# Scaling and high-half rounding of the first eight weight units moved from the Scalar engine to GpSimd

A Trainium2 kernel in raw Bass, reviewed for correctness before it was run.

## The reference

~~~python
import numpy as np
import jax
import jax.numpy as jnp
def _softmax(x, axis=-1):
    return jax.nn.softmax(x, axis=axis)
def _gelu(x):
    return jax.nn.gelu(x, approximate=True)
def _silu(x):
    return jax.nn.silu(x)
def _sigmoid(x):
    return jax.nn.sigmoid(x)
def _layernorm(x, axis=-1, eps=1e-05):
    m = jnp.mean(x, axis=axis, keepdims=True)
    v = jnp.var(x, axis=axis, keepdims=True)
    return (x - m) / jnp.sqrt(v + eps)
def _scatter_add(tgt, idx, src, axis=0):
    return tgt.at[idx].add(src)
def _segment_sum(src, seg, n):
    return jax.ops.segment_sum(src, seg, n)
kernel_name = 'mk_gnn_preln_d2_gnn_r8_89271d'
def setup_inputs(seed: int=0):
    np.random.seed(seed)
    _w = jnp.asarray
    def _rec_inputs():
        import jax
        import jax.numpy as jnp
        _gk = jax.random.key(seed)
        x = -8.776e-05 + 1 * jax.random.normal(jax.random.fold_in(_gk, 1), (1250, 512), jnp.float32)
        src = jax.random.randint(jax.random.fold_in(_gk, 2), (20000,), 0, 1250, jnp.int32)
        dst = jax.random.randint(jax.random.fold_in(_gk, 3), (20000,), 0, 1250, jnp.int32)
        _o = jnp.argsort(dst, stable=True)
        src = src[_o]
        dst = dst[_o]
        return (x, src, dst)
    x, src, dst = _rec_inputs()
    def _L0_gnn_setup():
        import jax, jax.numpy as jnp
        import numpy as np
        N_NODES = 1250
        IN_F = 512
        OUT_F = 512
        N_EDGES = 20000
        GRID_SIZE = 5
        SPLINE_ORDER = 3
        ALPHA = 0.2
        def _grid():
            step = 2.0 / GRID_SIZE
            return jnp.arange(-SPLINE_ORDER, GRID_SIZE + SPLINE_ORDER + 1, dtype=jnp.float32) * step - 1.0
        def _b_splines(x, grid):
            x = x[..., None]
            bases = ((x >= grid[:-1]) & (x < grid[1:])).astype(x.dtype)
            for p in range(1, SPLINE_ORDER + 1):
                left = (x - grid[:-(p + 1)]) / (grid[p:-1] - grid[:-(p + 1)]) * bases[..., :-1]
                right = (grid[p + 1:] - x) / (grid[p + 1:] - grid[1:-p]) * bases[..., 1:]
                bases = left + right
            return bases
        key = jax.random.key(seed)
        k1, k2, k3, k4, k5, k6 = jax.random.split(key, 6)
        h = jax.random.normal(k1, (N_NODES, IN_F), dtype=jnp.float32)
        edge_index = jax.random.randint(k2, (2, N_EDGES), 0, N_NODES, dtype=jnp.int64)
        xav = float(np.sqrt(2.0 / (IN_F + OUT_F))) * 1.414
        W = jax.random.normal(k3, (IN_F, OUT_F), dtype=jnp.float32) * xav
        a = jax.random.normal(k4, (2 * OUT_F, 1), dtype=jnp.float32) * float(np.sqrt(2.0 / (2 * OUT_F + 1)))
        base_w = jax.random.normal(k5, (OUT_F, IN_F), dtype=jnp.float32) * xav
        n_coef = GRID_SIZE + SPLINE_ORDER
        spline_w = jax.random.normal(k6, (OUT_F, IN_F, n_coef), dtype=jnp.float32) * 0.1
        return {'h': h, 'W': W, 'a': a, 'base_w': base_w, 'spline_w': spline_w, 'edge_index': edge_index}
    _L0_gnn_all = _L0_gnn_setup()
    _L0_gnn_in = {k: v for k, v in _L0_gnn_all.items() if k in ('W', 'a', 'base_w', 'spline_w')}
    del _L0_gnn_all
    def _L1_gnn_setup():
        import jax, jax.numpy as jnp
        import numpy as np
        BN_EPS = 1e-05
        N_NODES, N_EDGES, D, N_LAYERS = (6250, 50000, 512, 3)
        key = jax.random.key(seed)
        k_x, k_e, k_w = jax.random.split(key, 3)
        x = jax.random.normal(k_x, (N_NODES, D), dtype=jnp.float32)
        edge_index = jax.random.randint(k_e, (2, N_EDGES), 0, N_NODES, dtype=jnp.int64)
        W = jax.random.normal(k_w, (N_LAYERS, D, D), dtype=jnp.float32) * (1.0 / np.sqrt(D))
        b = jnp.zeros((N_LAYERS, D), dtype=jnp.float32)
        gamma = jnp.ones((N_LAYERS, D), dtype=jnp.float32)
        beta = jnp.zeros((N_LAYERS, D), dtype=jnp.float32)
        return {'x': x, 'edge_index': edge_index, 'W': W, 'b': b, 'gamma': gamma, 'beta': beta}
    _L1_gnn_all = _L1_gnn_setup()
    _L1_gnn_in = {k: v for k, v in _L1_gnn_all.items() if k in ('W', 'b', 'gamma', 'beta')}
    del _L1_gnn_all
    return {'x': x, 'src': src, 'dst': dst, 'L0_gnn_W': _L0_gnn_in['W'], 'L0_gnn_a': _L0_gnn_in['a'], 'L0_gnn_base_w': _L0_gnn_in['base_w'], 'L0_gnn_spline_w': _L0_gnn_in['spline_w'], 'L1_gnn_W': _L1_gnn_in['W'], 'L1_gnn_b': _L1_gnn_in['b'], 'L1_gnn_gamma': _L1_gnn_in['gamma'], 'L1_gnn_beta': _L1_gnn_in['beta']}
def reference(x, src, dst, L0_gnn_W, L0_gnn_a, L0_gnn_base_w, L0_gnn_spline_w, L1_gnn_W, L1_gnn_b, L1_gnn_gamma, L1_gnn_beta):
    import jax
    import jax.numpy as jnp
    def _L0_gnn_ref(h, W, a, base_w, spline_w, edge_index):
        import jax, jax.numpy as jnp
        import numpy as np
        N_NODES = 1250
        IN_F = 512
        OUT_F = 512
        N_EDGES = 20000
        GRID_SIZE = 5
        SPLINE_ORDER = 3
        ALPHA = 0.2
        def _grid():
            step = 2.0 / GRID_SIZE
            return jnp.arange(-SPLINE_ORDER, GRID_SIZE + SPLINE_ORDER + 1, dtype=jnp.float32) * step - 1.0
        def _b_splines(x, grid):
            x = x[..., None]
            bases = ((x >= grid[:-1]) & (x < grid[1:])).astype(x.dtype)
            for p in range(1, SPLINE_ORDER + 1):
                left = (x - grid[:-(p + 1)]) / (grid[p:-1] - grid[:-(p + 1)]) * bases[..., :-1]
                right = (grid[p + 1:] - x) / (grid[p + 1:] - grid[1:-p]) * bases[..., 1:]
                bases = left + right
            return bases
        HW = h @ W
        row, col = (edge_index[0], edge_index[1])
        s = HW @ a[:OUT_F, 0]
        t = HW @ a[OUT_F:, 0]
        e = jax.nn.leaky_relu(s[row] + t[col], negative_slope=ALPHA)
        m = jax.ops.segment_max(e, row, num_segments=N_NODES)
        ex = jnp.exp(e - m[row])
        den = jax.ops.segment_sum(ex, row, num_segments=N_NODES)
        att = ex / den[row]
        agg = jax.ops.segment_sum(att[:, None] * h[col], row, num_segments=N_NODES)
        grid = _grid()
        basis = _b_splines(agg, grid)
        out = jax.nn.silu(agg) @ base_w.T + jnp.einsum('nip,oip->no', basis, spline_w)
        return out
    def _L1_gnn_ref(x, W, b, gamma, beta, edge_index):
        import jax, jax.numpy as jnp
        import numpy as np
        BN_EPS = 1e-05
        N_NODES, N_EDGES, D, N_LAYERS = (6250, 50000, 512, 3)
        N = x.shape[0]
        loops = jnp.arange(N, dtype=edge_index.dtype)
        src = jnp.concatenate([edge_index[0], loops])
        dst = jnp.concatenate([edge_index[1], loops])
        deg = jax.ops.segment_sum(jnp.ones(src.shape, jnp.float32), dst, num_segments=N)
        dinv = jax.lax.rsqrt(deg)
        norm = dinv[src] * dinv[dst]
        for l in range(W.shape[0]):
            h = x @ W[l].T
            agg = jax.ops.segment_sum(h[src] * norm[:, None], dst, num_segments=N) + b[l]
            mean = jnp.mean(agg, axis=0)
            var = jnp.mean((agg - mean) ** 2, axis=0)
            xn = (agg - mean) * jax.lax.rsqrt(var + BN_EPS)
            x = jax.nn.relu(gamma[l] * xn + beta[l])
        return x
    edge_index = jnp.stack([src, dst])
    h = jnp.maximum(_layernorm(x, axis=-1), 0.0)
    x = x + _L0_gnn_ref(h, L0_gnn_W, L0_gnn_a, L0_gnn_base_w, L0_gnn_spline_w, edge_index)
    h = jnp.maximum(_layernorm(x, axis=-1), 0.0)
    x = x + _L1_gnn_ref(h, L1_gnn_W, L1_gnn_b, L1_gnn_gamma, L1_gnn_beta, edge_index)
    return x
_drawn_inputs = setup_inputs
def setup_inputs(seed=0):
    import zlib
    import numpy as np
    out = dict(_drawn_inputs(seed))
    spreads = {'L1_gnn_b': (0.0, 0.1), 'L1_gnn_gamma': (1.0, 0.2), 'L1_gnn_beta': (0.0, 0.1)}
    factors = {}
    for name, (base, spread) in spreads.items():
        noise = np.random.default_rng([zlib.crc32(name.encode()), seed]).standard_normal(out[name].shape)
        drawn = base * np.exp(spread * noise) if base else spread * noise
        out[name] = jnp.asarray(drawn.astype(out[name].dtype))
    for name, factor in factors.items():
        out[name] = (out[name] * factor).astype(out[name].dtype)
    return out
~~~

## The kernel before

This version passed the check below.

Parts that the change does not touch are left out, as marked.

~~~python
from contextlib import ExitStack
import concourse.bass as bass
from concourse import mybir
F32 = mybir.dt.float32
F32R = mybir.dt.float32r
F16 = mybir.dt.float16
BF16 = mybir.dt.bfloat16
I32 = mybir.dt.int32
ALU = mybir.AluOpType
ACT = mybir.ActivationFunctionType
AX = mybir.AxisListType.X
P = 128
N = 1250
D = 512
E = 20000
LAYERS = 3
NT = -(-N // P)
NP = NT * P
DC = D // P
NG = 3
G = 418
NGP = NG * G
TAIL = N - (NT - 1) * P
LASTG = N - (NG - 1) * G
STRIP = 4
FINE = 32
KS = 5
WIN = P // FINE
STRIPS = NP // STRIP
THR = STRIPS + 2
VIS = 16
GROUPS = STRIPS // VIS
MOV = NT * STRIP
PER_BANK = VIS // 2
SLOT_SETS = ((0, 4 * VIS), (4 * VIS, STRIPS))
SUB = 16
STEPS = NP // SUB
WIDE = NT * SUB
CHUNKS = KS * P // WIN
EP = CHUNKS * P
NO_NODE = 4096
FAN = 4
BUFS = 3
LOTS = CHUNKS // VIS
SPL = 8
KB = SPL + 1
BLK = DC * D
INV_STEP = 2.5
LEAK = 0.2
BEND = 1 - LEAK
EPS = 1e-5
PAIR = 2
UNITS = KB * DC // PAIR
HALVES = DC // PAIR
TWINS = SPL // 2
TURNS = TWINS * HALVES
RING = 6
EARLY = 2
EXS = 4
YB = 4
SQUARE_BLOCKS = KB
FIRST_TILES = 5
V_STATS = {1: (0, 1), 2: (2,), 5: (5, 6), 6: (7, 8)}
V_DONE = {2: (0, 3), 7: (5, 9)}
S_STATS = {0: 4, 6: 9}
VECTORS_AT = {1: (0, 1), 2: (2, 3)}
VECTORS_OUT, BOUND_AT = 3, 4
BOUND = 1.02
ORDER, ORDER_SUM, ORDER_FLAG = 3, 5, 6
ROOTS_A, ROOTS_B = 2, 8
SCALES_A, SCALES_B = 4, 10
TURN_AT = (5, 6, 8, 9, 11, 12, 14, 15, 16, 17)
COLS = 4
ROW_AT, ST_AT, WA_AT, NORM_AT = 256, 384, 448, 460
ROUND_AT = 2
GROUP_TILES = ((0, 2), (2, 4), (4, 6), (6, 8), (8, 10))
OUT_AFTER = {3: 0, 5: 1, 7: 2}
ROWS_AT = (11, 17)
SCALE_STEP, SQUARES_STEP = 6, 4
WEIGHTS_AT = {7: 0, 8: 1}
AGG_NEEDED = (2, 4, 5)
DEG_AT = 256
SLOTS = 2
ERING = 3
HALF = 2 * P
WEIGHT_SCALE = 4096.0
LATE = 8
LATE_TURN = (0, 1, 1, 2, 2, 3, 3, 4, 5, 6)
XH_FREE = 9
XL_FREE = 14
LN_TILES = ((0, 6), (6, 10))
MEAN_BANKS = (4, 5, 0)
PIECES = [(c, 0, N) for c in range(DC - 1)] + [(DC - 1, g * G, min((g + 1) * G, N)) for g in range(NG)]
VAR_BANKS = (6, 1)
SUM_BANK = (7, 4, 4)
def build(nc, x, xT, src_flat, dst_flat, WT, a_c, wk, gwT, gvec, outT):
    c16_dram = nc.dram_tensor("c16_scratch", (P, NT, NP), F16, kind="Internal").ap()
    dv_dram = nc.dram_tensor("dv_scratch", (NP,), F32, kind="Internal").ap()
    with ExitStack() as ctx:
        def sem(name):
            return ctx.enter_context(nc.semaphore(name))
        base = 16512
        used = {}
        def at(name, col, shape, dt):
            size = 1
            for s in shape:
                size *= s
            size = size * (2 if dt in (F16, BF16) else 4)
            used[name] = (col, col + -(-size // 4))
            return nc.alloc_sbuf_tensor_at(name, [P, *shape], dt, offset=base + 4 * col)
        Z1, Z2, Z3, Z4, Z5 = 0, 12800, 31232, 36352, 50432
        AT = at("AT", Z1, [SLOTS, 2, NT, HALF], F16)
        SHIFTED = at("SHIFTED", Z1 + 5120, [NP], F32)
        OMW = at("OMW", Z1, [2, VIS, WIDE], F16)
        C16 = at("C16", Z1 + 6400, [NT, NP], F16)
        Wt = at("Wt", Z1, [DC, D], F32)
        hT = at("hT", Z1 + 2048, [2, DC, P], F32)
        wcol = at("wcol", Z1 + 3072, [DC, COLS], F32)
        wjunk = at("wjunk", Z1 + 3104, [DC], F32)
# ... lines 120 to 124 left out
        JST = at("JST", Z1 + 4096, [2, D], F16)
        BF = at("BF", Z1 + 4608, [KS, THR], F16)
# ... lines 127 to 130 left out
        XT = at("XT", Z1, [DC, NGP], F32)
        LNS = at("LNS", Z1 + 5024, [NP], F32)
# ... lines 133 to 135 left out
        GWH = at("GWH", Z2, [DC, D], F32R)
        XH = at("XH", Z2 + 2048, [DC, NP], F32R)
        XL = at("XL", Z2 + 7168, [DC, NP], F32R)
        GSQ = at("GSQ", Z2 + 16384, [BLK], F16)
        GSQ1 = at("GSQ1", Z2 + 12288, [BLK], F16)
        GWf = at("GWf", Z4 + 11520, [DC, D], F32)
        GWL = at("GWL", Z2 + 16384, [DC, D], F32R)
        hx = at("hx", Z3, [NT, D], F32)
        EX = at("EX", Z4 + 2560, [ERING, NP], F32)
        MSK = at("MSK", Z4 + 2560, [ERING, 2 * NP], F16)
        HL = at("HL", Z4 + 6400, [2, 2, NP], F16)
        AGG = at("AGG", Z3, [DC, NGP], F32)
        Z = at("Z", Z3, [DC, NGP], F32)
        hH = at("hH", Z4, [NT, D], F16)
        hL = at("hL", Z4 + 11520, [NT, D], F16)
        OR = at("OR", Z4 + 5120, [BUFS, VIS, P], F16)
        OM = at("OM", Z4 + 8192, [BUFS, VIS, MOV], F16)
# ... lines 153 to 157 left out
        JSD = at("JSD", Z4 + 8960, [P], F32)
        UC = PAIR * G
# ... lines 160 to 165 left out
        BHL = at("BHL", Z1 + 6400, [RING, 2, PAIR, G], F16)
# ... lines 167 to 169 left out
        YH = at("YH", Z4 + 3400, [NT, D], F16)
        YL = at("YL", Z4 + 5960, [NT, D], F16)
# ... lines 172 to 195 left out
        near = small("near", [NT])
        wsc = small("wsc", [4])
        dvc = small("dvc", [NT])
        gpar = small("gpar", [3, LAYERS, DC])
# ... lines 200 to 227 left out
        LOW = at("LOW", dvb_at, [NP], F32)
# ... lines 229 to 236 left out
        bank = ctx.enter_context(nc.psum_tensor("bank", [P, 8, 512], F32))
# ... lines 238 to 324 left out
        sumsq_done = sem("sumsq_done")
        wscale_set = sem("wscale_set")
        wk_high = sem("wk_high")
        wk_low = sem("wk_low")
        c16_out = sem("c16_out")
        c16_in = sem("c16_in")
# ... lines 331 to 401 left out
        def twin(n):
            return n // TURNS, TWINS - 1 - n % TURNS // HALVES, n % HALVES
        def weights(u):
            return WK0[:, u, :, :] if u < 2 else WKh[:, u - 2, :, :]
        def raw_weights(u):
            return WKf[:, u // 2, u % 2 * (BLK // 2):(u % 2 + 1) * (BLK // 2)]
        def ks(i):
# ... lines 409 to 421 left out
        def _(sp):
# ... lines 423 to 453 left out
                if l > 0:
                    sp.wait_ge(gw_low, l)
                    sp.wait_ge(gw_squares, l)
                sp.dma_start(GWf[:, :, :], gwT[l].rearrange("(c p) o -> p c o", p=P)).then_inc(gw_in, 16)
                if l == 0:
                    sp.wait_ge(dvc_set, 1)
                    with nc.allow_non_contiguous_dma(reason="a column of each tile of nodes"):
                        sp.dma_start(bass.AP(dv_dram.tensor, 0, [[1, P], [P, NT]]), dvc[:, :]).then_inc(dv_out, 16)
                    sp.wait_ge(dv_out, 16)
                    sp.dma_start(dvb[:, :], bass.AP(dv_dram.tensor, 0, [[0, P], [1, NP]])).then_inc(dvb_set, 16)
                    sp.wait_ge(k_used, NG * UNITS + RING)
                    sp.wait_ge(c16_out, 16 * NT)
                    sp.dma_start(C16[:, :, :], c16_dram).then_inc(c16_in, 16)
            for i, (c, n0, n1) in enumerate(PIECES):
                sp.wait_ge(out_set, i + 1)
                sp.dma_start(outT[c * P:(c + 1) * P, n0:n1], Z[:, c, n0:n1]).then_inc(stored, 16)
            sp.wait_ge(stored, 16 * len(PIECES))
        @block.gpsimd
        def _(pool):
            nc.gpsimd.memset(hx[:, NT - 1, :], 0.0).then_inc(pads_set, 1)
            nc.gpsimd.iota(thr[:, :], pattern=[[STRIP, THR]], base=0, channel_multiplier=0,
                           allow_small_or_imprecise_dtypes=True)
            nc.gpsimd.iota(chunk[:, :], pattern=[[P, KS]], base=0, channel_multiplier=1,
                           allow_small_or_imprecise_dtypes=True)
            nc.gpsimd.iota(negs[:, :], pattern=[[-STRIP, STRIPS]], base=0, channel_multiplier=0,
                           allow_small_or_imprecise_dtypes=True)
            nc.gpsimd.iota(iota[:, :], pattern=[[1, WIDE]], base=0, channel_multiplier=0,
                           allow_small_or_imprecise_dtypes=True)
            nc.gpsimd.iota(koff[:, :], pattern=[[WIDE, STEPS]], base=0, channel_multiplier=0,
                           allow_small_or_imprecise_dtypes=True).then_inc(consts_set, 1)
            nc.gpsimd.memset(ident[:, :], 0.0)
            pool.drain()
            nc.gpsimd.affine_select(out=ident[:, :], in_=ident[:, :], compare_op=ALU.not_equal, fill=1.0, base=0,
                                    pattern=[[-1, P]], channel_multiplier=1)
            pool.drain()
            nc.gpsimd.tensor_copy(ident16[:, :], ident[:, :]).then_inc(consts_set, 1)
            for t in range(NT):
                pool.wait_ge(h_high, t + 1)
                nc.gpsimd.tensor_tensor(hL[:, t, :], hx[:, t, :], hH[:, t, :], ALU.subtract).then_inc(h_low, 1)
            pool.wait_ge(agg_unit, DC * len(GROUP_TILES))
            nc.gpsimd.memset(XT[:, :, N:NGP], 0.0).then_inc(xpad_set, 1)
            nc.gpsimd.memset(LNS[:, NGP:NP], 0.0).then_inc(xpad_set, 1)
            def split_weights(l):
                pool.wait_ge(gw_high, l + 1)
                nc.gpsimd.tensor_tensor(GWL[:, :, :], GWf[:, :, :], GWH[:, :, :].bitcast(F32), ALU.subtract
                                        ).then_inc(gw_low, 1)
            pool.wait_ge(wk_low, 2 * KB)
            pool.wait_ge(gw_squares, 1)
            split_weights(0)
            pool.wait_ge(k_used, (NG - 1) * UNITS + RING + XH_FREE)
            nc.gpsimd.memset(XH[:, :, N:NP].bitcast(F32), 0.0).then_inc(xpads_zero, 1)
            pool.wait_ge(k_used, (NG - 1) * UNITS + RING + XL_FREE)
            nc.gpsimd.memset(XL[:, :, N:NP].bitcast(F32), 0.0).then_inc(xpads_zero, 1)
            pool.wait_ge(c16_in, 16)
            for t in range(NT):
                d = C16[:, t, t * P:(t + 1) * P]
                nc.gpsimd.tensor_tensor(d, d, ident16[:, :], ALU.add).then_inc(cf_set, 1)
            for l in range(1, LAYERS):
                pool.wait_ge(y_done, NT * l)
                split_weights(l)
        @block.scalar
        def _(act):
            act.wait_ge(consts2_set, 1)
            nc.scalar.activation(mv[:, 0, 0:1], tiny[:, 0:1], ACT.Sqrt)
            act.drain()
            act.wait_ge(src_in, 16)
            nc.scalar.copy(s16[:, :, :], sT[:, :, :]).then_inc(s16_set, 1)
            def rows_fanned(i):
                k0, k1 = SLOT_SETS[i]
                act.wait_ge(split_done, i + 1)
                nc.scalar.copy(rwin[:, k0:k1, :], wide(rI[:, k0:k1], FAN)).then_inc(rwin_set, 1)
            def copy_group(n):
                act.wait_ge(sub_counted, n + 1)
                b0 = 4 + 2 * (n % 2)
                src = bank[:, b0:b0 + 2, 0:PER_BANK * MOV].rearrange("p b (w j) -> p j b w", j=NT)
                dst = C16[:, :, n * VIS * STRIP:(n + 1) * VIS * STRIP].rearrange("p j (b w) -> p j b w", b=2)
                nc.scalar.copy(dst, src).then_inc(sub_copied, 1)
            def statistics(t):
                if t < FIRST_TILES:
# ... lines 533 to 608 left out
                for t in range(NT):
                    if n == TURN_AT[t] - 1:
                        activations(t)
                for b in range(2):
                    if n == ROWS_AT[b]:
                        rows_low(b)
            columns_out()
            rows_low(2)
            def exponential(s):
                act.wait_ge(bent, s + 1)
                act.wait_ge(exp_bias, s + 1)
                nc.scalar.activation(ex(s), ex(s), ACT.Exp, bias=bex[:, s:s + 1]).then_inc(exps, 1)
            def weight_high(s):
                act.wait_ge(inv_set, s + 1)
                if s >= 2:
                    q, full = place(s - 2)
                    act.wait_ge(hi_in[q], full)
                nc.scalar.mul(HL[:, s % 2, 0, :], ex(s), rden[:, s:s + 1]).then_inc(att_high, 1)
            def aggregated(i, k0, k1):
                t0 = GROUP_TILES[i][0] * P
                for k in range(k0, k1):
                    act.wait_ge(agg_unit, DC * i + k + 1)
                    nc.scalar.mul(AGG[:, k, t0:t0 + width_of(i)], sums_of(i, k), 1.0 / WEIGHT_SCALE).then_inc(agg_out, 1)
            def weights_high(u):
                act.wait_ge(wscale_set, 1)
                if u >= 2:
                    act.wait_ge(wk_low, u - 1)
                nc.scalar.mul(weights(u)[:, 0, :], raw_weights(u), wsc[:, 0:1]).then_inc(wk_high, 1)
            exponential(0)
            exponential(1)
            weight_high(0)
            for s in range(1, NT):
                weight_high(s)
                if s + 1 < NT:
                    exponential(s + 1)
                if s - 1 in OUT_AFTER:
                    aggregated(OUT_AFTER[s - 1], 2, DC)
                if s in OUT_AFTER:
                    aggregated(OUT_AFTER[s], 0, 2)
                if s in WEIGHTS_AT:
                    weights_high(WEIGHTS_AT[s])
            nc.scalar.activation(mv[:, 1, 0:1], tiny[:, 0:1], ACT.Silu)
            def agg_half(g, h):
                return AGG[:, PAIR * h:PAIR * h + PAIR, g * G:(g + 1) * G]
            def as_half(ap):
                return ap.rearrange("p (c n) -> p c n", c=PAIR)
            def middle(n):
                g, j, h = twin(n)
                if n >= 3:
                    act.wait_ge(k_cube, n - 2)
                nc.scalar.activation(as_half(kr[:, n % 3, :]), agg_half(g, h), ACT.Abs, bias=cen[:, j:j + 1],
                                     scale=INV_STEP).then_inc(k_far, 1)
            def nearest(n):
                act.wait_ge(k_far, n + 1)
                nc.scalar.activation(kr[:, n % 3, :], kr[:, n % 3, :], ACT.Abs, bias=cen[:, 4:5]).then_inc(k_near, 1)
            def clipped(n):
                act.wait_ge(k_near, n + 1)
                if n >= 2:
                    act.wait_ge(k_cube, n - 1)
                nc.scalar.activation(ka[:, n % 2, :], kr[:, n % 3, :], ACT.Relu, bias=cen[:, 5:6], scale=-1.0)
                nc.scalar.activation(kr[:, n % 3, :], kr[:, n % 3, :], ACT.Relu, bias=cen[:, 6:7], scale=-1.0
                                     ).then_inc(k_clip, 1)
            def scratch_free(i):
                if i >= 2:
                    act.wait_ge(k_low, i - 1)
            def squares_of(n, i):
                act.wait_ge(k_clip, n + 1)
                scratch_free(i)
                nc.scalar.activation(ks(i)[:, :], ka[:, n % 2, :], ACT.Square, scale=(1.0 / 6.0) ** 0.5)
                if n >= 2:
                    act.wait_ge(k_val, n - 1)
                nc.scalar.activation(kb[:, n % 2, :], kr[:, n % 3, :], ACT.Square, scale=(4.0 / 6.0) ** 0.5
                                     ).then_inc(k_sq, 1)
            def silu_of(g, h):
                act.wait_ge(agg_out, DC * AGG_NEEDED[g])
                scratch_free(silu_item(g, h))
                nc.scalar.activation(as_half(ks(silu_item(g, h))[:, :]), agg_half(g, h), ACT.Silu).then_inc(k_silu, 1)
            def silu_high(g, h):
                act.wait_ge(k_silu, g * HALVES + h + 1)
                act.wait_ge(k_used, silu_unit(g, h) + 1)
                nc.scalar.copy(BHL[:, silu_unit(g, h) % RING, 0, :, :], as_half(ks(silu_item(g, h))[:, :])
                               ).then_inc(k_high, 1)
            def turn_high(n):
                act.wait_ge(k_val, n + 1)
                if n >= 2:
                    act.wait_ge(k_lower, n - 1)
                nc.scalar.copy(kh[n % 2][:, 0, :], ks(turn_item(n))[:, :]).then_inc(k_high, 1)
            act.wait_ge(c16_out, 16 * NT)
            silu_of(0, 0)
            act.wait_ge(att_low, NT)
            silu_of(0, 1)
            silu_high(0, 0)
            silu_high(0, 1)
            aggregated(3, 0, DC)
            weights_high(2)
            weights_high(3)
            silu_of(1, 0)
            silu_of(1, 1)
            silu_high(1, 0)
            silu_high(1, 1)
            weights_high(4)
            weights_high(5)
            for s in (NT - 2, NT - 1):
                q, full = place(s)
                act.wait_ge(hi_in[q], full)
                act.wait_ge(lo_in[q], full)
            middle(0)
            nearest(0)
            clipped(0)
            squares_of(0, turn_item(0))
            aggregated(4, 0, DC)
            weights_high(6)
            weights_high(7)
            turn_high(0)
            middle(1)
            nearest(1)
            clipped(1)
            middle(2)
            nearest(2)
            for u in range(LATE, 2 * KB):
                if LATE_TURN[u - LATE] == 0:
                    weights_high(u)
            for n in range(1, NG * TURNS):
                i = turn_item(n)
                if n == 2 * TURNS:
                    silu_of(2, 0)
                    turn_high(n - 1)
                    silu_of(2, 1)
                    silu_high(2, 0)
                squares_of(n, i)
                if n + 1 < NG * TURNS:
                    clipped(n + 1)
                if n + 2 < NG * TURNS:
                    middle(n + 2)
                if n == 2 * TURNS:
                    silu_high(2, 1)
                elif n >= 2:
                    turn_high(n - 1)
                if n + 2 < NG * TURNS:
                    nearest(n + 2)
                for u in range(LATE, 2 * KB):
                    if LATE_TURN[u - LATE] == n:
                        weights_high(u)
            turn_high(NG * TURNS - 1)
            def gw_squared(l, out):
                act.wait_ge(gw_in, 16 * (l + 1))
                nc.scalar.activation(out[:, :], GWf[:, :, :].rearrange("p c o -> p (c o)"), ACT.Square,
                                     accum_out=gsx[:, l, 0:1]).then_inc(gw_squares, 1)
            def width(g):
                return min((g + 1) * G, N) - g * G
            def high_part(g):
                act.wait_ge(ln_dev, g + 1)
# ... lines 761 to 778 left out
            nc.scalar.activation(dvc[:, :], dvc[:, :], ACT.Sqrt, bias=1.0).then_inc(degs_out, 1)
            act.wait_ge(wk_low, 2 * KB)
            gw_squared(0, GSQ)
            act.wait_ge(k_used, (NG - 1) * UNITS + RING + 2 * HALVES)
# ... lines 783 to 820 left out
        def _(dve):
            V = nc.vector
# ... lines 823 to 832 left out
            dve.drain()
            V.memset(wsc[:, :], 0.0).then_inc(consts2_set, 1)
            for i, (free, n) in enumerate(((g_onehots_used, 2), (g_copied, 1), (k_used, RING),
                                           (kan_copied, 1), (y_low, YB), (z_out, YB))):
# ... lines 837 to 843 left out
            for k in range(KS):
                V.tensor_scalar(BF[:, k, :], thr[:, :], dF[:, k:k + 1], None, ALU.is_gt).then_inc(firsts_in, 1)
            V.tensor_copy(d16[:, :, :], dT[:, :, :]).then_inc(d16_set, 1)
            dve.wait_ge(firsts_done, 1)
            V.tensor_copy(first16[:, :], bank[:, 3, 0:THR]).then_inc(strips_first, 1)
            dve.wait_ge(strips_first, 1)
            for k in range(KS):
                V.tensor_scalar(Sel[:, k, :], first16[:, 0:STRIPS], chunk[:, k:k + 1], None, ALU.is_equal
                                ).then_inc(picks_set, 1)
            def split(i):
# ... lines 854 to 856 left out
                dve.drain()
                V.tensor_scalar(rI[:, k0:k1], sI[:, k0:k1], P - 1, None, ALU.bitwise_and).then_inc(split_done, 1)
                V.tensor_scalar(jI[:, k0:k1], sI[:, k0:k1], 7, None, ALU.arith_shift_right)
                dve.drain()
                dve.wait_ge(keys_done, i + 1)
                V.scalar_tensor_tensor(kwin[:, k0:k1, :], wide(bank[:, (0, 2)[i], k0:k1], FAN), float(NT),
                                       wide(jI[:, k0:k1], FAN), ALU.mult, ALU.add).then_inc(kwin_set, 1)
            def stationary(buf, index):
                V.tensor_tensor(fours(OR[:, buf, :, :]), rows_of(iota[:, 0:P], VIS), fanned(index, P), ALU.is_equal)
# ... lines 866 to 882 left out
            def row_scales(i, t0, t1, t2):
# ... lines 884 to 886 left out
                V.scalar_tensor_tensor(lnr[:, 1, t0:t1], mvx[:, t0:t1, 0:1].rearrange("p t k -> p (t k)"), -1.0,
                                       lnr[:, 0, t0:t1], ALU.mult, ALU.mult)
                V.tensor_tensor(lnr[:, 1, t1:t2], mv[:, 1, t1:t2], lnr[:, 0, t1:t2], ALU.mult).then_inc(ln_rows, 1)
            def block_squares():
                dve.wait_ge(sq_done, 1)
                V.tensor_tensor_reduce(out=JSD[:, :], in0=ident[:, :], in1=bank[:, 3, 0:P], scale=1.0, scalar=0.0,
                                       op0=ALU.mult, op1=ALU.add, accum_out=wss[:, 0:1]).then_inc(sq_read, 1)
            def order_check():
                V.tensor_tensor(drise[:, :, :], dT[:, :, 1:FINE + 1], dT[:, :, 0:FINE], ALU.subtract)
                V.tensor_tensor(rises[0:1, :], first16[0:1, 1:STRIPS + 1], first16[0:1, 0:STRIPS], ALU.subtract)
                dve.drain()
                V.tensor_scalar(flat2(jrise[:, :, :]), flat2(drise[:, :, :]), 0.0, None, ALU.is_lt, ALU.add,
                                accum_out=flag[:, 0:1])
                V.tensor_scalar(rises[0:1, :], rises[0:1, :], float(WIN - 1), None, ALU.is_gt, ALU.add,
                                accum_out=flag[0:1, 1:2]).then_inc(rises_set, 1)
            def order_flag():
# ... lines 903 to 909 left out
            def bounds():
                dve.wait_ge(bound_in, 1)
                V.tensor_scalar(bnd[:, 1:2], bnd[:, 0:1], LEAK, None, ALU.mult).then_inc(bound_set, 1)
            split(0)
            for n in range(GROUPS):
# ... lines 915 to 942 left out
            with dve.If(bad > 0):
# ... lines 944 to 946 left out
                dve.drain()
                V.tensor_scalar(rI[:, 0:CHUNKS], sI[:, 0:CHUNKS], P - 1, None, ALU.bitwise_and)
                V.tensor_scalar(jI[:, 0:CHUNKS], sI[:, 0:CHUNKS], 7, None, ALU.arith_shift_right)
                dve.drain()
                V.tensor_copy(rall[:, :, :], wide(rI[:, 0:CHUNKS], FAN))
                V.scalar_tensor_tensor(kall[:, :], bank[:, 6, 0:CHUNKS], float(NT), jI[:, 0:CHUNKS], ALU.mult, ALU.add)
                dve.drain()
                with dve.Fori(0, STEPS) as n:
                    dve.drain()
                    V.tensor_scalar(kcur[:, :, :], wide(kall[:, :], FAN), koff[:, bass.ds(n, 1)], None, ALU.subtract
                                    ).then_inc(g_kcur, 1)
                    with dve.Fori(0, LOTS // 2) as q:
# ... lines 959 to 970 left out
            def largest(s):
                if s >= ERING:
                    dve.wait_ge(att_low, s - ERING + 1)
                V.tensor_scalar(mask_of(s), C16[:, s, :], 1.0, None, ALU.min).then_inc(mask_set, 1)
                dve.wait_ge(rows_copied, 3)
                dve.wait_ge(mask_set, s + 1)
                V.tensor_tensor_reduce(out=mask_of(s), in0=mask_of(s), in1=SHIFTED[:, :], scale=1.0, scalar=0.0,
                                       op0=ALU.mult, op1=ALU.max, accum_out=mx[:, 0, s:s + 1]).then_inc(masked, 1)
            def bias_column(s):
                t = slice(s, s + 1)
                dve.wait_ge(masked, s + 1)
                V.scalar_tensor_tensor(mx[:, 1, t], mx[:, 0, t], -1.0, near[:, t], ALU.mult, ALU.add)
                V.scalar_tensor_tensor(mx[:, 2, t], mx[:, 0, t], -LEAK, bnd[:, 1:2], ALU.mult, ALU.add)
                dve.drain()
                V.tensor_tensor(bex[:, t], mx[:, 1, t], mx[:, 2, t], ALU.min).then_inc(exp_bias, 1)
# ... lines 986 to 988 left out
            def attention(s):
                dve.wait_ge(exps, s + 1)
                V.scalar_tensor_tensor(ex(s), ex(s), 2.0, C16[:, s, :], ALU.min, ALU.mult, accum_out=den[:, s:s + 1]
                                       ).then_inc(att_set, 1)
                dve.wait_ge(att_set, s + 1)
                V.tensor_scalar(den[:, s:s + 1], den[:, s:s + 1], 1e-30, 1.0 / WEIGHT_SCALE, ALU.max, ALU.mult)
                dve.drain()
                V.reciprocal(rden[:, s:s + 1], den[:, s:s + 1]).then_inc(inv_set, 1)
            def attention_low(s):
                dve.wait_ge(att_high, s + 1)
                if s >= 2:
                    q, full = place(s - 2)
                    dve.wait_ge(lo_in[q], full)
                V.scalar_tensor_tensor(HL[:, s % 2, 1, :], ex(s), rden[:, s:s + 1], HL[:, s % 2, 0, :], ALU.mult, ALU.subtract
                                       ).then_inc(att_low, 1)
            dve.wait_ge(sub_counted, GROUPS)
# ... lines 1005 to 1007 left out
            def weight_scale():
                dve.wait_ge(sumsq_done, 1)
                V.tensor_scalar(wsc[:, 1:2], bank[:, 3, 0:1], 1e-30, None, ALU.add)
                dve.drain()
                V.tensor_scalar(wsi[:, 0:1], wsc[:, 1:2].bitcast(I32), 23, None, ALU.arith_shift_right)
                dve.drain()
                V.tensor_scalar(wsi[:, 1:2], wsi[:, 0:1], 125, None, ALU.subtract)
                dve.drain()
                V.tensor_scalar(wsi[:, 0:1], wsi[:, 1:2], 1, None, ALU.arith_shift_right)
                dve.drain()
                V.tensor_scalar(wsi[:, 1:2], wsi[:, 0:1], -1, 141, ALU.mult, ALU.add)
                dve.drain()
                V.tensor_scalar(wsc[:, 0:1].bitcast(I32), wsi[:, 1:2], 23, None, ALU.arith_shift_left).then_inc(wscale_set, 1)
                dve.wait_ge(wscale_set, 1)
                V.reciprocal(wsc[:, 1:2], wsc[:, 0:1])
            def weights_low(m):
                dve.wait_ge(wk_high, m + 1)
                V.scalar_tensor_tensor(weights(m)[:, 1, :], raw_weights(m), wsc[:, 0:1], weights(m)[:, 0, :],
                                       ALU.mult, ALU.subtract).then_inc(wk_low, 1)
            def flat(ap):
                return ap.rearrange("p c n -> p (c n)")
            def cube_outer(n, i):
                dve.wait_ge(k_sq, n + 1)
                V.tensor_tensor(ks(i)[:, :], ka[:, n % 2, :], ks(i)[:, :], ALU.mult)
            def cube_inner(n):
                V.tensor_tensor(kb[:, n % 2, :], kr[:, n % 3, :], kb[:, n % 2, :], ALU.mult).then_inc(k_cube, 1)
            def spline(n, i):
                dve.wait_ge(k_cube, n + 1)
                V.tensor_tensor(ks(i)[:, :], ks(i)[:, :], kb[:, n % 2, :], ALU.subtract).then_inc(k_val, 1)
            def above(n):
                g, j, h = twin(n)
                dve.wait_ge(agg_out, DC * AGG_NEEDED[g])
                V.tensor_scalar(km[:, :].rearrange("p (c n) -> p c n", c=PAIR),
                                AGG[:, PAIR * h:PAIR * h + PAIR, g * G:(g + 1) * G], (j - 1.5) / INV_STEP, None,
                                ALU.is_ge).then_inc(k_mask, 1)
            def silu_low(g, h):
# ... lines 1044 to 1053 left out
            def upper(n):
# ... lines 1055 to 1058 left out
                mask = bass.AP(km[:, :].tensor, km[:, :].offset, [km[:, :].ap[0], [0, 2], km[:, :].ap[1]])
                V.tensor_tensor(both(u), kh[n % 2], mask, ALU.mult).then_inc(k_upper, 1)
            def lower(n):
                u = turn_unit(n)
# ... lines 1063 to 1065 left out
            def copied(g):
# ... lines 1067 to 1069 left out
                for c in range(DC):
                    xc = XT[:, c, g * G:(g + 1) * G]
                    ins = V.scalar_tensor_tensor(xc, bank[:, 4 * (g % 2) + c, 0:G], wsc[:, 1:2], xc, ALU.mult, ALU.add)
                ins.then_inc(kan_copied, 1)
            V.tensor_scalar(near[:, :], st[:, :, 3:4].rearrange("p t k -> p (t k)"), bnd[:, 0:1], None, ALU.add)
            for s in range(2):
                largest(s)
# ... lines 1077 to 1086 left out
            for s in range(2, NT):
# ... lines 1088 to 1094 left out
                if s == SQUARES_STEP:
# ... lines 1096 to 1098 left out
                    dve.wait_ge(sq_read, 1)
                    V.tensor_copy(wsc[:, 0:1], wss[:, 0:1]).then_inc(sumsq_set, 1)
                if s == SCALE_STEP:
                    weight_scale()
# ... lines 1103 to 1121 left out
            lower(0)
            for u in range(LATE, 2 * KB):
                if LATE_TURN[u - LATE] == 0:
                    weights_low(u)
            def input_bounds():
                dve.wait_ge(gpar_in, 16)
                V.memset(gsx[:, 0, 1:2], 2.0)
                for l in range(1, LAYERS):
                    for k in range(2):
                        q = gpar[:, 1 + k, l, :]
                        V.tensor_tensor_reduce(out=gxj[:, l - 1, k, :], in0=q, in1=q, scale=1.0, scalar=0.0, op0=ALU.mult,
                                               op1=ALU.add, accum_out=gxw[:, l - 1, k:k + 1])
                dve.drain()
                for l in range(1, LAYERS):
                    ins = V.scalar_tensor_tensor(gsx[:, l, 1:2], gxw[:, l - 1, 0:1], float(NGP), gxw[:, l - 1, 1:2],
                                                 ALU.mult, ALU.add)
                ins.then_inc(gx_set, 1)
            for n in range(1, NG * TURNS):
# ... lines 1140 to 1161 left out
                if not fresh:
                    lower(n - 1)
                for u in range(LATE, 2 * KB):
                    if LATE_TURN[u - LATE] == n:
                        weights_low(u)
            above(NG * TURNS - 1)
# ... lines 1168 to 1177 left out
            def centered(g):
                dve.wait_ge(ln_sum, g + 1)
                for c in range(DC):
                    ins = V.scalar_tensor_tensor(AGG[:, c, g * G:(g + 1) * G], bank[:, MEAN_BANKS[g], 0:G], -1.0 / D,
                                                 XT[:, c, g * G:(g + 1) * G], ALU.mult, ALU.add)
                ins.then_inc(ln_dev, 1)
            def squares_added(g):
# ... lines 1185 to 1192 left out
            def inverse(i):
# ... lines 1194 to 1196 left out
                dve.drain()
                V.tensor_tensor(dvl[:, 0, t], dvl[:, 0, t], rsd[:, t], ALU.mult).then_inc(ln_inv, 1)
            def feature_scale(l):
                dve.wait_ge(gw_sums, l + 1)
# ... lines 1201 to 1216 left out
                V.reciprocal(yback[:, l:l + 1], yscale[:, l:l + 1])
                V.tensor_scalar(dvl[:, l, :], dvc[:, :], yscale[:, l:l + 1], None, ALU.mult).then_inc(gw_scale, 1)
            def feature_low(l, t):
                dve.wait_ge(y_high, l * NT + (t + 1))
                V.scalar_tensor_tensor(YL[:, t, :], bank[:, YB + t % YB, :], dvl[:, l, t:t + 1], YH[:, t, :],
                                       ALU.mult, ALU.subtract).then_inc(y_low, 1)
            dve.wait_ge(degs_out, 1)
            V.reciprocal(dvc[:, :], dvc[:, :]).then_inc(dvc_set, 1)
# ... lines 1225 to 1259 left out
            for l in range(LAYERS):
# ... lines 1261 to 1264 left out
                for c in range(DC):
                    for g in range(NG):
# ... lines 1267 to 1270 left out
                        V.scalar_tensor_tensor(Z[:, c, g * G:(g + 1) * G], bank[:, u % YB, 0:G], yback[:, l:l + 1],
                                               dvb[:, g * G:(g + 1) * G], ALU.mult, ALU.mult).then_inc(z_out, 1)
                        dve.drain()
                        V.bn_stats(bnz[:, g, :], Z[:, c, g * G:min((g + 1) * G, N)])
# ... lines 1275 to 1286 left out
                    V.scalar_tensor_tensor(bnc[:, 1, c:c + 1], bnc[:, 3, c:c + 1], bnc[:, 0, c:c + 1], beta,
                                           ALU.mult, ALU.add).then_inc(bn_set, 1)
                    if c >= 1 and not last:
                        finish(l, c - 1, last)
# ... lines 1291 to 1294 left out
        def _(pe):
# ... lines 1296 to 1437 left out
            for i, (t0, t1) in enumerate(GROUP_TILES):
# ... lines 1439 to 1442 left out
                if i == 1:
                    pe.wait_ge(sumsq_set, 1)
                    mm(bank[:, 3, 0:1], ones[:, :], wsc[:, 0:1], start=True, stop=True).then_inc(sumsq_done, 1)
            def means(g):
                pe.wait_ge(ln_added, g + 1)
# ... lines 1448 to 1474 left out
            pe.wait_ge(bent, NT)
            pe.wait_ge(wscale_set, 1)
            pe.wait_ge(wk_low, HALVES)
            silu_units(0)
            pe.wait_ge(agg_out, DC * len(GROUP_TILES))
            silu_units(1)
            for g in range(NG):
# ... lines 1482 to 1484 left out
                for t in range(TURNS):
                    n, u = g * TURNS + t, HALVES + 2 * t
                    pe.wait_ge(k_upper, n + 1)
                    if g == 0:
                        pe.wait_ge(wk_low, u + 1)
                    unit(g, u, turn_unit(n))
                    if g == 2 and t == TURNS - 3:
# ... lines 1492 to 1496 left out
                    if g == 0:
                        pe.wait_ge(wk_low, u + 2)
                    unit(g, u + 1, turn_unit(n) + 1)
                    if g == 2 and t == TURNS - 2:
# ... lines 1501 to 1553 left out
_ORDER = ["x", "xT", "src_flat", "dst_flat", "WT", "a_c", "wk", "gwT", "gvec"]
def kernel(**inputs):
# ... lines 1556 to 1580 left out
    aps = [nc.dram_tensor(f"in_{k}", arrays[k].shape, mybir.dt.from_np(arrays[k].dtype), kind="ExternalInput").ap()
           for k in _ORDER]
    out = nc.dram_tensor("outT", (D, N), F32, kind="ExternalOutput").ap()
# ... lines 1584 to 1587 left out
~~~

## The change

The Scalar engine carries the exponentials, the copies of the aggregate and the spline activations, and it also rounded every weight unit to its fp16 high half. This version gives the first eight units to GpSimd, which is idle after the `hL` loop, as a `tensor_scalar` multiply by `wsc[:, 0:1]`. The handshake with the Vector engine keeps its form: `wk_high` counts high halves, `wk_low` counts low halves, and unit `u` waits for `wk_low` to reach `u - 1`. The Scalar engine keeps the late units, from `LATE` onward, between its spline turns.

~~~diff
--- before.py
+++ after.py
@@ -76,9 +76,8 @@
 GROUP_TILES = ((0, 2), (2, 4), (4, 6), (6, 8), (8, 10))
 OUT_AFTER = {3: 0, 5: 1, 7: 2}
 ROWS_AT = (11, 17)
 SCALE_STEP, SQUARES_STEP = 6, 4
-WEIGHTS_AT = {7: 0, 8: 1}
 AGG_NEEDED = (2, 4, 5)
 DEG_AT = 256
 SLOTS = 2
 ERING = 3
@@ -489,8 +488,13 @@
             nc.gpsimd.tensor_copy(ident16[:, :], ident[:, :]).then_inc(consts_set, 1)
             for t in range(NT):
                 pool.wait_ge(h_high, t + 1)
                 nc.gpsimd.tensor_tensor(hL[:, t, :], hx[:, t, :], hH[:, t, :], ALU.subtract).then_inc(h_low, 1)
+            pool.wait_ge(wscale_set, 1)
+            for u in range(LATE):
+                if u >= 2:
+                    pool.wait_ge(wk_low, u - 1)
+                nc.gpsimd.tensor_scalar(weights(u)[:, 0, :], raw_weights(u), wsc[:, 0:1], None, ALU.mult).then_inc(wk_high, 1)
             pool.wait_ge(agg_unit, DC * len(GROUP_TILES))
             nc.gpsimd.memset(XT[:, :, N:NGP], 0.0).then_inc(xpad_set, 1)
             nc.gpsimd.memset(LNS[:, NGP:NP], 0.0).then_inc(xpad_set, 1)
             def split_weights(l):
@@ -644,10 +648,8 @@
                 if s - 1 in OUT_AFTER:
                     aggregated(OUT_AFTER[s - 1], 2, DC)
                 if s in OUT_AFTER:
                     aggregated(OUT_AFTER[s], 0, 2)
-                if s in WEIGHTS_AT:
-                    weights_high(WEIGHTS_AT[s])
             nc.scalar.activation(mv[:, 1, 0:1], tiny[:, 0:1], ACT.Silu)
             def agg_half(g, h):
                 return AGG[:, PAIR * h:PAIR * h + PAIR, g * G:(g + 1) * G]
             def as_half(ap):
@@ -699,16 +701,12 @@
             silu_of(0, 1)
             silu_high(0, 0)
             silu_high(0, 1)
             aggregated(3, 0, DC)
-            weights_high(2)
-            weights_high(3)
             silu_of(1, 0)
             silu_of(1, 1)
             silu_high(1, 0)
             silu_high(1, 1)
-            weights_high(4)
-            weights_high(5)
             for s in (NT - 2, NT - 1):
                 q, full = place(s)
                 act.wait_ge(hi_in[q], full)
                 act.wait_ge(lo_in[q], full)
@@ -716,10 +714,8 @@
             nearest(0)
             clipped(0)
             squares_of(0, turn_item(0))
             aggregated(4, 0, DC)
-            weights_high(6)
-            weights_high(7)
             turn_high(0)
             middle(1)
             nearest(1)
             clipped(1)
~~~

## The check

The check is the build for the chip, then a run in the instruction-level simulator with its race detector on. The run must end, and the outputs must be finite and agree with the reference within bounds. The ways it can end:

A. it passes
B. a data race: two accesses to the same memory (SBUF, PSUM or DRAM) that nothing orders, a PSUM bank conflict among them
C. a semaphore race: a wait that different increments can meet, or an increment or clear that is not ordered with a wait and can change what the wait sees
D. deadlock or hang: instructions wait on each other for ever, whether the build finds the cycle, the simulator stops, or the run times out
E. NaN or inf turns up in an output or on the way
F. wrong values: finite, but they differ from the reference by more than the check allows
G. a read of memory that was never written or still holds another tile's data, or an access out of bounds
H. the build refuses the kernel: no space, an operand or instruction that the hardware rules do not allow, or a check of the builder such as low-precision accumulation
I. the chip stops the program with an error

## The review, before the run

**Semaphore `wk_high`.** It had one producer and now has two. GpSimd increments it for u = 0..7 and the Scalar engine for u = 8..17, so the total is still 8 + 10 = 18. The consumer is `dve.wait_ge(wk_high, m + 1)` in `weights_low(m)`. It treats the count as an index, which is sound only if the increments come in unit order.

- Within GpSimd, program order gives that.
- At the handover, GpSimd's unit 7 waits `wk_low >= 6`. The Scalar engine's unit 8 waits `wscale_set >= 1` and `wk_low >= u - 1 = 7`.
- `wk_low >= 7` means `weights_low(0..6)` are done, which proves only seven increments of `wk_high`. It says nothing about unit 7 on GpSimd.
- With the count at 7, either GpSimd's unit 7 or the Scalar engine's unit 8 can make it 8. `weights_low(7)` waits for exactly 8.
- If unit 8 comes first, the Vector engine subtracts `weights(7)[:, 0, :]` before it is written. After that `wk_low` reaches 8, and unit 9 writes over raw unit 7 while GpSimd may still be reading it.

**Could another wait close the gap?** Before unit 8 the Scalar engine runs `turn_high(0)`, `middle(1)`, `nearest(1)`, `clipped(1)`, `middle(2)` and `nearest(2)`.

- `middle` has no wait for n < 3. `nearest` and `clipped` wait here only on the Scalar engine's own `k_far` and `k_near`.
- `turn_high(0)` waits `k_val >= 1`, from `spline(0)`. That orders unit 8 after `weights_low(7)` only if the Vector engine issues `weights_low(7)` before `spline(0)`.
- Those Vector lines are left out. The old Scalar order was `squares_of(0)`, `aggregated(4)`, units 6 and 7, `turn_high(0)`. This suggests the cubes and `spline(0)` first, with low halves 6 and 7 filling the time before `upper(0)`. In that order nothing closes the gap.
- The old code needed no such edge, because one engine made units 7 and 8 in program order. The Trainium skill's "Trainium Architecture — The Big Picture" says separate engines synchronize only through semaphores.

**In-place weights.** `weights(u)` for u >= 2 is `WKh[:, u - 2]`. A unit takes 1024 words in either form, and Z2 has 18432 words, which is 18 raw units. The `wk_low >= u - 1` wait fits `WKh` lying over `WKf`. For GpSimd's units 2..7, low(u-2) has read the raw unit, and it had waited for GpSimd's own increment. Safe.

**`WK0`.** Units 0 and 1 may now be written from the Vector engine's step 6, not after the Scalar engine's steps 7 and 8. Its address is left out. Z4 seems to have 2432 free words between `JSD` (ending at 9088) and `hL` (11520), enough for 2048. A small doubt remains.

**`wsc` and the weight load.** GpSimd waits `wscale_set`, raised by the last write of `wsc[:, 0:1]`. The chain back through `sumsq_done`, `sumsq_set` and `sq_done` appears to cover the load of all the weights. Safe as before.

**Deadlock.** GpSimd's chain needs `wscale_set` and `wk_low` up to 6. `weights_low(0..5)` needs only GpSimd's increments. The `XT` and `LNS` pad writes now come later, still after `agg_unit >= 20`. A wait on `xpad_set` ahead of `weights_low(5)` would hang, but `XT` and `LNS` are read only after all the weight units are rounded. Unlikely.

**Build.** `WEIGHTS_AT` is deleted. A use in the hidden Vector lines would stop the build. The operands are SBUF only, with a `[P, 1]` fp32 scalar. The skill's "GPSIMD Engine Reference" bars PSUM access, and none is made.

**Numerics.** It is the same fp32 product rounded to fp16, and the low half is taken against the stored high half.

The place deserving least trust is the handover from GpSimd's unit 7 to the Scalar engine's unit 8 on `wk_high`.

Chances: A 22%, B 9%, C 60%, D 2%, E 1%, F 1%, G 1%, H 3%, I 1%.

Forecast: C

## The result

The version failed with a semaphore race.

~~~text
SemaphoreRace: Activation (I-686) increments semaphore 194:wk_high from 8 to 9 and is not ordered after DVE (I-1810)'s wait for it >= 8, which can be met by Pool (I-327) (incremented it to 8) and also by this update: on hardware the wait may pass after either.
~~~

## The repair

A later version passed the same check. Against the failing version:

~~~diff
--- before.py
+++ after.py
@@ -318,18 +318,19 @@
         att_high = sem("att_high")
         att_low = sem("att_low")
         agg_unit = sem("agg_unit")
         agg_out = sem("agg_out")
         xpad_set = sem("xpad_set")
         sumsq_set = sem("sumsq_set")
         sumsq_done = sem("sumsq_done")
         wscale_set = sem("wscale_set")
         wk_high = sem("wk_high")
+        wk_early = sem("wk_early")
         wk_low = sem("wk_low")
         c16_out = sem("c16_out")
         c16_in = sem("c16_in")
         k_far = sem("k_far")
         k_near = sem("k_near")
         k_clip = sem("k_clip")
         k_sq = sem("k_sq")
         k_cube = sem("k_cube")
         k_mask = sem("k_mask")
@@ -487,19 +488,19 @@
             pool.drain()
             nc.gpsimd.tensor_copy(ident16[:, :], ident[:, :]).then_inc(consts_set, 1)
             for t in range(NT):
                 pool.wait_ge(h_high, t + 1)
                 nc.gpsimd.tensor_tensor(hL[:, t, :], hx[:, t, :], hH[:, t, :], ALU.subtract).then_inc(h_low, 1)
             pool.wait_ge(wscale_set, 1)
             for u in range(LATE):
                 if u >= 2:
                     pool.wait_ge(wk_low, u - 1)
-                nc.gpsimd.tensor_scalar(weights(u)[:, 0, :], raw_weights(u), wsc[:, 0:1], None, ALU.mult).then_inc(wk_high, 1)
+                nc.gpsimd.tensor_scalar(weights(u)[:, 0, :], raw_weights(u), wsc[:, 0:1], None, ALU.mult).then_inc(wk_early, 1)
             pool.wait_ge(agg_unit, DC * len(GROUP_TILES))
             nc.gpsimd.memset(XT[:, :, N:NGP], 0.0).then_inc(xpad_set, 1)
             nc.gpsimd.memset(LNS[:, NGP:NP], 0.0).then_inc(xpad_set, 1)
             def split_weights(l):
                 pool.wait_ge(gw_high, l + 1)
                 nc.gpsimd.tensor_tensor(GWL[:, :, :], GWf[:, :, :], GWH[:, :, :].bitcast(F32), ALU.subtract
                                         ).then_inc(gw_low, 1)
             pool.wait_ge(wk_low, 2 * KB)
             pool.wait_ge(gw_squares, 1)
@@ -1011,19 +1012,22 @@
                 dve.drain()
                 V.tensor_scalar(wsi[:, 0:1], wsi[:, 1:2], 1, None, ALU.arith_shift_right)
                 dve.drain()
                 V.tensor_scalar(wsi[:, 1:2], wsi[:, 0:1], -1, 141, ALU.mult, ALU.add)
                 dve.drain()
                 V.tensor_scalar(wsc[:, 0:1].bitcast(I32), wsi[:, 1:2], 23, None, ALU.arith_shift_left).then_inc(wscale_set, 1)
                 dve.wait_ge(wscale_set, 1)
                 V.reciprocal(wsc[:, 1:2], wsc[:, 0:1])
             def weights_low(m):
-                dve.wait_ge(wk_high, m + 1)
+                if m < LATE:
+                    dve.wait_ge(wk_early, m + 1)
+                else:
+                    dve.wait_ge(wk_high, m + 1 - LATE)
                 V.scalar_tensor_tensor(weights(m)[:, 1, :], raw_weights(m), wsc[:, 0:1], weights(m)[:, 0, :],
                                        ALU.mult, ALU.subtract).then_inc(wk_low, 1)
             def flat(ap):
                 return ap.rearrange("p c n -> p (c n)")
             def cube_outer(n, i):
                 dve.wait_ge(k_sq, n + 1)
                 V.tensor_tensor(ks(i)[:, :], ka[:, n % 2, :], ks(i)[:, :], ALU.mult)
             def cube_inner(n):
                 V.tensor_tensor(kb[:, n % 2, :], kr[:, n % 3, :], kb[:, n % 2, :], ALU.mult).then_inc(k_cube, 1)
~~~

## Which parts matter

Each of these was run through the same check:

- only the part of the repair at lines 327 to 327 (from `wk_low = sem("wk_low")`) of the failing version: failed with a semaphore race, as before
- the repair without its part at lines 496 to 496 (from `nc.gpsimd.tensor_scalar(weights(u)[:, 0, :], raw_weights(u), wsc[:, 0:`) of the failing version: deadlocked ("DeadlockException: Deadlock detected! / simulate(): machine quiescent with 26 timeline(s) still parked — deadlock: /   core 0 I-1782: parked on SemWait { wait: SyncWait { sync_type: semaphore, id: 195, ant_name: Some("wk_early"), wait_mode: sem_ge_imm, wait_value: Some(1), wait_reg: None }, receive_overhead_ns: 7 }")
- the repair without its part at lines 1020 to 1020 (from `dve.wait_ge(wk_high, m + 1)`) of the failing version: deadlocked ("DeadlockException: Deadlock detected! / simulate(): machine quiescent with 26 timeline(s) still parked — deadlock: /   core 0 I-1782: parked on SemWait { wait: SyncWait { sync_type: semaphore, id: 194, ant_name: Some("wk_high"), wait_mode: sem_ge_imm, wait_value: Some(1), wait_reg: None }, receive_overhead_ns: 7 }")

## Why

**The fault.** The change gives `wk_high` a second producer. GpSimd's loop `for u in range(LATE)` ends each trip in `.then_inc(wk_high, 1)`. The Scalar engine keeps `weights_high(u)` for u = 8 to 17, which increments the same semaphore. The total is still 8 + 10 = 18. The Vector engine's `dve.wait_ge(wk_high, m + 1)` reads the count as "unit m is written", which holds only if the increments arrive in unit order.

**The arithmetic.** GpSimd's eighth trip is unit 7 and waits `wk_low >= 6`. The Scalar engine's first remaining unit is 8, since `LATE_TURN[0]` is 0, and it waits `wk_low >= 7`.

- Seven low halves prove that `weights_low(6)` passed its wait for 7, so seven high halves exist. They say nothing about unit 7.
- `weights_low(7)` waits for 8. With the count at 7, GpSimd's unit 7 or the Scalar engine's unit 8 can supply the eighth increment.

In the run GpSimd came first ("incremented it to 8") and the Scalar engine then went "from 8 to 9". The checker objects because that second increment "is not ordered after" the Vector engine's wait for 8. These numbers match units 7 and 8.

The waits for 1 to 7 are safe. The Scalar engine's first increment comes after `weights_low(6)` through `wk_low >= 7`, and so after those waits.

Before unit 8, `turn_high(0)` waits `k_val >= 1`. The message shows that neither this nor another path orders unit 8 after `weights_low(7)`'s wait. The Vector lines that would place `weights_low(7)` against `spline(0)` are left out.

**The repair.** It has three parts, each needed:

- `wk_early = sem("wk_early")` declares a second semaphore. Alone it changes nothing: that run failed with the same kind of race.
- GpSimd's loop increments `wk_early`. Without this part the run deadlocked on `wk_early` >= 1. The Vector engine's `weights_low(0)` waits for an increment that no line makes.
- `weights_low` waits `wk_early` for `m < LATE`, and otherwise `wk_high` for `m + 1 - LATE`. Without this part the run deadlocked on `wk_high` >= 1. The waiter is `weights_low(0)`, the Vector engine's first low half. Only the Scalar engine now raises `wk_high`, and its first such instruction, unit 8, waits `wk_low >= 7`. That needs `weights_low(6)`, which stands later in the Vector engine's stream.

**Cure or silence.** It is a cure. Each semaphore has one producer that increments in unit order, so a count names a unit again. `weights_low(7)` needs GpSimd's eighth increment, and unit 9's `wk_low >= 8` now implies that GpSimd has finished unit 7.

The rest of the change stays as it was in the version that passed: the move to GpSimd, the removal of `WEIGHTS_AT`, and the later `XT` and `LNS` pads. None of it is at fault.

**Not settled.** No run shows the bad order happening or a wrong value from it. An alternative, making unit 8 wait for `wk_low >= 8`, would also order the two increments by the code shown; not run.

## On a chip

It could do harm on a chip: if the Scalar engine's unit 8 finished before GpSimd's unit 7, the Vector engine could form unit 7's low half from a high half not yet written, which could give wrong weights, finite or not, and no wait in the code shown would prevent it. This rests on the code and on the Trainium skill's "Trainium Architecture — The Big Picture", by which engines run in parallel and synchronize only through semaphores. Whether real timing ever lets unit 8 come first is not shown.

## The review in hindsight

The review was right, in cause and in letter. The deciding step was to stop at the handover and ask what `wk_low >= 7` proves: "proves only seven increments of `wk_high`. It says nothing about unit 7 on GpSimd." From there it named the two candidate increments and the exact wait, `weights_low(7)` for 8, which are the three parties in the tool's message.

It then looked for another edge that might save the version. It went through the Scalar engine's steps from `turn_high(0)` to unit 8 and found `turn_high(0)`'s `k_val >= 1` to be the only candidate among them. It said openly that the answer lay in Vector lines left out, and inferred the order from the old position of units 6 and 7. The message confirms that no such edge exists. The remaining doubts it listed, `WK0`, a hidden use of `WEIGHTS_AT` and the delayed pads, are closed, as far as the check can show, by the repaired version, which keeps these parts of the change and passes. No real flaw is found in the argument.

## What to carry to other kernels

When work moves from one engine to another, list every semaphore that the moved instructions increment and count its producers. A matching total is not enough: if a wait uses the count as an index, two engines incrementing it must be ordered at the handover, and a wait that stops one unit short, as `wk_low >= 7` does here, does not by itself give that order. One semaphore per producer, with the consumer's wait values rebased, cured it here; changing only the producer or only the consumer deadlocked.
